# A change to a kernel

A Trainium2 kernel in raw Bass. Each change is traced through the code before it is run; then its result is given, and at the end why.

## The inputs

From the reference program:

~~~python
kernel_name = 'mk_audio_tower_d1_tok_audfeat768_r4_e4d5e6'
~~~

The reference program's inputs, by name, type and shape:

~~~text
x: float32 [128, 256, 192]
L0_tok_W_w: float32 [192, 192]
L0_tok_W_b: float32 [192]
L0_tok_b: float32 [192]
L0_tok_V_w: float32 [1, 192]
L0_tok_V_b: float32 [1]
L0_tok_P_w: float32 [192, 192]
L0_tok_P_b: float32 [192]
L0_attn_w_qkv: float32 [576, 192]
L0_attn_w_proj: float32 [192, 192]
L0_attn_b_proj: float32 [192]
L0_ffn_router_w: float32 [192, 4]
L0_ffn_router_b: float32 [4]
L0_ffn_w1: float32 [4, 192, 192]
L0_ffn_b1: float32 [4, 192]
L0_ffn_w2: float32 [4, 192, 192]
L0_ffn_b2: float32 [4, 192]
~~~

## The kernel

This version passes the check below. Parts that the changes do not touch are left out, as marked.

~~~python
import numpy as np
import concourse.bass as bass
from concourse import mybir
from contextlib import ExitStack
F32 = mybir.dt.float32
F16 = mybir.dt.float16
BF16 = mybir.dt.bfloat16
ALU = mybir.AluOpType
ACT = mybir.ActivationFunctionType
AX = mybir.AxisListType
C = 192
CA, CB = 128, 64
NT = 128
NP = 127
S = 256
HEADS, GRP, QUAD = 8, 2, 4
G8 = C // HEADS // 3
SCALE = float(C // HEADS) ** -0.5
# ... lines 19 to 24 left out
def seen(count):
    return max(count, 0) if isinstance(count, int) else count
def within(x, n):
    return not isinstance(x, int) or 0 <= x < n
# ... lines 29 to 38 left out
def setup(nc, t, dram):
    with ExitStack() as ctx:
        sb = lambda name, shape, dt: ctx.enter_context(nc.sbuf_tensor(name, shape, dt))
        sem = lambda name: ctx.enter_context(nc.semaphore(name))
# ... lines 43 to 52 left out
        loads += [(b2f[:, :], dram["b2"]),
# ... lines 54 to 56 left out
                  (t.brouter[:, :], dram["brouter"]), (t.b1[:, :], dram["b1"]),
# ... lines 58 to 90 left out
        def _(dve):
# ... lines 92 to 99 left out
            for name, _, a, b in splits:
                for src, k in ((a, 0), (b, 2)):
                    hi, lo = t.split[name][k], t.split[name][k + 1]
                    nc.vector.tensor_tensor(lo[:, :], src[:, :], hi[:, :], ALU.subtract)
            nc.vector.tensor_tensor(t.b2_lo[:, :], b2f[:, :], t.b2_hi[:, :], ALU.subtract)
def tokenize(nc, t, dram, NB):
    NG = NB // G
    with ExitStack() as ctx:
        sb = lambda name, shape, dt=F32: ctx.enter_context(nc.sbuf_tensor(name, shape, dt))
        ps = lambda name, shape, dt=F32: ctx.enter_context(nc.psum_tensor(name, shape, dt))
        sem = lambda name: ctx.enter_context(nc.semaphore(name))
# ... lines 111 to 114 left out
        score = sb("score", [128, 2, G, 4])
# ... lines 116 to 152 left out
        def _(sp):
            xt_d, xn_d = dram["xt"], dram["xn"]
            def load_xt(g, par):
                if within(g, NG):
                    sp.wait_ge(pe_a, seen(g * G - 4))
                    for dst, lo, hi in ((xt_a[:, par], 0, CA), (xt_b[0:CB, par], CA, C)):
                        src = xt_d[bass.ds(g, 1), :, lo:hi, :].rearrange("g b c s -> c (g b) s")
# ... lines 160 to 172 left out
        def _(pe):
            pe.wait_ge(ones, 3)
            def body(i, par, half):
                for k in range(G):
# ... lines 177 to 186 left out
                    if k == 0 and within(i - 1, NG):
                        pe.wait_ge(dve_score, seen(i * G))
                        nc.tensor.matmul(p_down[:, 0:2 * G], t.below[:, :], score[:, 1 - par, :, 0:2],
# ... lines 190 to 195 left out
                    if within(u, NB):
# ... lines 197 to 200 left out
                        for odd in range(2):
                            nc.tensor.matmul(pt[two][:, 0:128], xn[:, par, k, odd * C:odd * C + CA], band[:, two, odd, :],
                                             start=(odd == 0), stop=(odd == 1), skip_group_check=True)
                        for odd in range(2):
                            last = nc.tensor.matmul(pt[two][0:CB, 128:256], xn[:, par, k, odd * C + CA:(odd + 1) * C], band[:, two, odd, :],
                                                    start=(odd == 0), stop=(odd == 1), skip_group_check=True)
# ... lines 207 to 216 left out
        def _(act):
            def body(i, par, half):
                for k in range(G):
# ... lines 220 to 224 left out
                    if k == 1 and within(i - 1, NG):
                        act.wait_ge(dve_shifted, seen(i))
                        nc.scalar.activation(expo[:, :, :], shifted[:, :, :], ACT.Exp).then_inc(act_exp, 1)
# ... lines 228 to 239 left out
        def _(dve):
# ... lines 241 to 243 left out
            def softmax(i, par, step):
# ... lines 245 to 247 left out
                if step == 0:
                    dve.wait_ge(pe_down, seen(i))
                    nc.vector.tensor_copy(score[:, par, :, 2:4], p_down[:, 0:2 * G].rearrange("p (b l) -> p b l", l=2))\
                        .then_inc(dve_right, 1)
                    dve.wait_ge(dve_right, seen(i))
                    nc.vector.tensor_reduce(least[:, :], score[:, par, :, :], AX.X, ALU.max, negate=True).then_inc(dve_least, 1)
                    dve.wait_ge(dve_least, seen(i))
                    nc.vector.tensor_tensor(shifted[:, :, :], score[:, par, :, :],
                                            least[:, :].unsqueeze(2).broadcast_to([128, G, 4]), ALU.add).then_inc(dve_shifted, 1)
                elif step == 1:
                    dve.wait_ge(act_exp, seen(i))
                    nc.vector.tensor_reduce(total[:, :], expo[:, :, :], AX.X, ALU.add).then_inc(dve_total, 1)
# ... lines 260 to 268 left out
            def body(i, par, half):
                for k in range(G):
                    n, two = i * G + k, k % 2
                    if within(n, NB):
                        dve.wait_ge(act_tanh, seen(n + 1))
                        for odd in range(2):
                            last = nc.vector.tensor_tensor_reduce(out=tanhs[:, two, odd * C:(odd + 1) * C], in0=tanhs[:, two, odd * C:(odd + 1) * C],
                                                                  in1=t.vw[:, :], scale=1.0, scalar=t.vb[:, 0:1], op0=ALU.mult,
                                                                  op1=ALU.add, accum_out=score[:, par, k, odd:odd + 1])
# ... lines 278 to 287 left out
                            last = nc.vector.scalar_tensor_tensor(out=band[:, 1 - two, odd, :], in0=t.below[:, :],
                                                                  scalar=weight_up[:, up, kk, odd:odd + 1],
                                                                  in1=diag[:, 1 - two, odd, :], op0=ALU.mult, op1=ALU.add)
                        last.then_inc(dve_band, 1)
                    u = n - 2 * G - 1
                    if within(u, NB):
                        dve.wait_ge(act_h, seen(u + 1))
                        nc.vector.bn_stats(t.stats[:, bass.ds(u * 6, 6)], t.h[:, bass.ds(u * C, C)]).then_inc(dve_stats, 1)
            loop(dve, body)
        @block.gpsimd
        def _(pool):
            def body(i, par, half):
                for k in range(G):
                    n, two = i * G + k, k % 2
                    u = n - 2 * G + 1
                    if within(u, NB):
                        up, kk = (par, k + 1) if k < G - 1 else (1 - par, 0)
                        if k == G - 1:
                            pool.wait_ge(dve_weight, seen(i))
                        pool.wait_ge(dve_band, seen(u - 1))
                        nc.gpsimd.tensor_tensor(diag[:, 1 - two, :, :], t.ident[:, :].unsqueeze(1).broadcast_to([128, 2, 128]),
                                                weight[:, up, kk, 0:2].unsqueeze(2).broadcast_to([128, 2, 128]), ALU.mult)\
                            .then_inc(pool_diag, 1)
            loop(pool, body)
def norm_terms(nc, t, NB, name):
    with ExitStack() as ctx:
        sb = lambda n, shape: ctx.enter_context(nc.sbuf_tensor(name + n, shape, F32))
        step, var_made, root_made = (ctx.enter_context(nc.semaphore(name + n)) for n in ("step", "var_made", "root_made"))
        mean, gap, sq, var = (sb(x, [128, NB]) for x in ("mean", "gap", "sq", "var"))
        st = t.stats[:, 0:6 * NB].rearrange("p (b s) -> p b s", s=6)
        block = ctx.enter_context(nc.Block())
        @block.vector
        def _(dve):
            nc.vector.tensor_tensor(mean[:, :], st[:, :, 1], st[:, :, 4], ALU.add)
            nc.vector.tensor_tensor(gap[:, :], st[:, :, 1], st[:, :, 4], ALU.subtract)
            nc.vector.tensor_tensor(var[:, :], st[:, :, 2], st[:, :, 5], ALU.add).then_inc(step, 1)
            dve.wait_ge(step, 1)
            nc.vector.tensor_tensor(sq[:, :], gap[:, :], gap[:, :], ALU.mult)
            nc.vector.tensor_scalar(var[:, :], var[:, :], 1.0 / C, EPS, ALU.mult, ALU.add).then_inc(step, 1)
            dve.wait_ge(step, 2)
            nc.vector.scalar_tensor_tensor(out=var[:, :], in0=sq[:, :], scalar=0.25, in1=var[:, :],
                                           op0=ALU.mult, op1=ALU.add).then_inc(var_made, 1)
            dve.wait_ge(root_made, 1)
            nc.vector.scalar_tensor_tensor(out=t.shift[:, 0:NB], in0=mean[:, :], scalar=-0.5, in1=t.rstd[:, 0:NB],
                                           op0=ALU.mult, op1=ALU.mult)
        @block.gpsimd
        def _(pool):
            pool.wait_ge(var_made, 1)
            nc.gpsimd.tensor_tensor(t.rstd[:, 0:NB], var[:, :], t.half[:, 0:NB], ALU.pow).then_inc(root_made, 1)
def attend(nc, t, NB):
    with ExitStack() as ctx:
        sb = lambda name, shape, dt=F32: ctx.enter_context(nc.sbuf_tensor(name, shape, dt))
        ps = lambda name, shape, dt=F32: ctx.enter_context(nc.psum_tensor(name, shape, dt))
        sem = lambda name: ctx.enter_context(nc.semaphore(name))
        M = 3
        hn = sb("hn", [128, 256])
        x_hi = sb("x_hi", [128, 2, 128], F16)
        x_lo = sb("x_lo", [128, 128], F16)
        qn = sb("qn", [128, M, 3, HEADS, 32], F16)
        kn = sb("kn", [128, M, 3, HEADS, 32], F16)
        vn = sb("vn", [128, M, 3, HEADS, 32])
        kt = sb("kt", [128, M, GRP, 3, 128], F16)
        qt = sb("qt", [128, M, GRP, 2, 128], F16)
        qm = sb("qm", [128, M, GRP, 3, 128], F16)
        top4 = sb("top4", [128, M, HEADS, 4])
        top1 = sb("top1", [128, M, HEADS])
        probs = sb("probs", [128, HEADS, 768])
        ot = sb("ot", [128, 3, 128])
        inv = sb("att_inv", [128, GRP, 3, QUAD])
        att = sb("att", [128, 256])
        y_hi = sb("y_hi", [128, 2, 128], F16)
        y_lo = sb("y_lo", [128, 128], F16)
        p_max = [ps("p_max0", [128, 4, 128]), ps("p_max1", [128, 4, 128])]
        p_max5 = ps("p_max5", [128, 4, 128])
        p_s = [ps("p_s0", [128, 4, 128]), ps("p_s1", [128, 4, 128])]
        p_s5 = ps("p_s5", [128, 4, 128])
        p_o = ps("p_o", [128, 4, 128])
        p_x = ps("p_x", [128, 512])
        p_x16 = p_x[:, :].bitcast(F16)
        consts = sem("consts")
# ... lines 368 to 381 stand in the diff
        dve_inv = [sem(f"dve_inv{g}") for g in range(GRP)]
        dve_att = [sem(f"dve_att{g}") for g in range(GRP)]
        pe_att, act_y, dve_y = sem("pe_attt"), sem("act_y"), sem("dve_y")
        pe_proj, pool_bias, dve_h = sem("pe_proj"), sem("pool_bias"), sem("dve_h")
        dve_dup = sem("dve_dup")
        dve_st = sem("dve_st")
        block = ctx.enter_context(nc.Block())
        def loop(eng, body):
            for i in range(-3, 2):
                body(i, i % M)
            triples = (NB - 5) // M
            with eng.Fori(0, triples) as j:
                for r in range(M):
                    body(j * M + (2 + r), (2 + r) % M)
            for i in range(2 + M * triples, NB + 1):
                body(i, i % M)
        @block.tensor
        def _(pe):
            pe.wait_ge(consts, 3)
            wqkv, wproj = t.split["wqkv"], t.split["wproj"]
            last_reader = ((dve_lo, 2), (dve_qm[1], 0), (dve_qkn, 2), (act_kt, 2), (dve_qt, 2), (dve_qm[0], 1), (dve_y, -1), (dve_h, -1))
            def bank_read(i, s):
                while not isinstance(i, int) or i >= -3:
                    i, s = (i, s - 1) if s else (i - 1, HEADS - 1)
                    reader, d = last_reader[s]
                    if within(i + d, NB):
                        return reader, i + d + 1
                return consts, 0
            def shared(i, m, s):
                if s == 0 and within(i + 2, NB):
                    pe.wait_ge(act_ln, seen(i + 3))
                    pe.wait_ge(*bank_read(i, s))
                    nc.tensor.transpose(p_x[:, 0:128], hn[:, 0:128], t.ident[:, :])
                    nc.tensor.transpose(p_x[:, 128:256], hn[:, 128:256], t.ident[:, :]).then_inc(pe_hnt, 1)
                if s == 1 and within(i, NB):
                    pe.wait_ge(*bank_read(i, s))
                    q_with_max(i, m, 1)
                if s == 2 and within(i + 2, NB):
                    pe.wait_ge(dve_lo, seen(i + 3))
                    pe.wait_ge(*bank_read(i, s))
                    matmul_split(nc, p_x[:, :], (x_hi[:, 0, :], x_lo[:, :], x_hi[:, 1, :]),
                                 [w[:, :] for w in wqkv]).then_inc(pe_qkv, 1)
                if s == 3 and within(i + 2, NB):
                    pe.wait_ge(*bank_read(i, s))
                    b = (m + 2) % M
                    for g in range(GRP):
                        for kind in range(3):
                            o = g * 3 + kind
                            last = nc.tensor.transpose(p_x16[:, o * 128:(o + 1) * 128],
                                                       kn[:, b, kind, QUAD * g:QUAD * (g + 1), :].rearrange("p h d -> p (h d)"),
                                                       t.ident16[:, :])
                    last.then_inc(pe_kt, 1)
                if s == 4 and within(i + 2, NB):
                    pe.wait_ge(*bank_read(i, s))
                    b = (m + 2) % M
                    for g in range(GRP):
                        for kind in range(2):
                            o = g * 2 + kind
                            last = nc.tensor.transpose(p_x16[:, o * 128:(o + 1) * 128],
                                                       qn[:, b, kind, QUAD * g:QUAD * (g + 1), :].rearrange("p h d -> p (h d)"),
                                                       t.ident16[:, :])
                    last.then_inc(pe_qt, 1)
                if s == 5 and within(i + 1, NB):
                    pe.wait_ge(*bank_read(i, s))
                    q_with_max(i + 1, (m + 1) % M, 0)
                if s == 6 and within(i - 1, NB):
                    pe.wait_ge(*bank_read(i, s))
                    pe.wait_ge(dve_dup, seen(i))
                    nc.tensor.transpose(p_x[:, 0:128], att[:, 0:128], t.ident[:, :])
                    nc.tensor.transpose(p_x[:, 128:256], att[:, 128:256], t.ident[:, :]).then_inc(pe_att, 1)
                if s == 7 and within(i - 1, NB):
                    pe.wait_ge(*bank_read(i, s))
                    matmul_split(nc, p_x[:, 0:C], (y_hi[:, 0, :], y_lo[:, :], y_hi[:, 1, :]),
                                 [w[:, :] for w in wproj]).then_inc(pe_proj, 1)
            def q_with_max(b, m, g):
                pe.wait_ge(dve_m[g], seen(b + 1))
                for kind in range(3):
                    last = nc.tensor.transpose(p_x16[:, kind * 128:(kind + 1) * 128],
# ... lines 460 to 512 stand in the diff
                    blocks = (slice(0, 2), slice(0, 3, 2), slice(1, 3))[kind]
                    for j in range(QUAD):
                        h = QUAD * g + j
                        last = nc.tensor.matmul(p_o[32 * j:32 * j + 32, blocks, :], vn[0:NP, m, kind, h, :],
                                                probs[0:NP, h, kind * 256:(kind + 1) * 256].rearrange("p (x q) -> p x q", x=2),
                                                start=(kind == 0), stop=(kind == 2), skip_group_check=True)
                if half == 1:
                    last.then_inc(pe_o[g], 1)
            def outputs_back(b, g):
                pe.wait_ge(act_o[g], seen(b + 1))
                for x in range(3):
                    last = nc.tensor.transpose(p_o[:, x, :], ot[:, x, :], t.ident[:, :])
                last.then_inc(pe_on[g], 1)
# ... lines 526 to 532 stand in the diff
                        outputs_back(i - 1, 1)
                    if 4 <= s < 6 and within(i, NB):
                        outputs(i, m, 0, s - 4)
                    if s == 6 and within(i, NB):
                        outputs_back(i, 0)
            loop(pe, body)
        @block.scalar
        def _(act):
            def body(i, m):
                b2 = (m + 2) % M
                for s in range(HEADS):
                    if s == 0 and within(i + 2, NB):
                        act.wait_ge(pe_hnt, seen(i + 3))
                        act.wait_ge(pe_qkv, seen(i + 2))
                        nc.scalar.activation(x_hi[:, :, :], p_x[:, 0:256].rearrange("p (a n) -> p a n", a=2), ACT.Copy)\
                            .then_inc(act_hi, 1)
                    if s == 2 and within(i - 1, NB):
                        outputs_out(i - 1, 1)
                    if s == 2 and within(i + 2, NB):
                        act.wait_ge(pe_qkv, seen(i + 3))
                        nc.scalar.activation(qn[:, b2, 0:2, :, 0:G8],
                                             p_x[:, 0:128].rearrange("p (a h d) -> p a h d", a=2, d=G8), ACT.Copy)
                        nc.scalar.activation(kn[:, b2, :, :, 0:G8],
                                             p_x[:, 128:320].rearrange("p (a h d) -> p a h d", a=3, d=G8), ACT.Copy)\
                            .then_inc(act_high, 1)
                        nc.scalar.activation(vn[:, b2, :, :, 0:G8],
                                             p_x[:, 320:512].rearrange("p (a h d) -> p a h d", a=3, d=G8), ACT.Copy)\
                            .then_inc(act_v, 1)
                    if s == 3 and within(i + 2, NB):
                        act.wait_ge(pe_kt, seen(i + 3))
                        nc.scalar.activation(kt[:, b2, :, :, :].rearrange("p g k n -> p (g k n)"), p_x16[:, 0:768], ACT.Copy)\
                            .then_inc(act_kt, 1)
                    if s == 6 and within(i, NB):
                        outputs_out(i, 0)
                    if s == 6 and within(i - 1, NB):
# ... lines 568 to 575 stand in the diff
                        for o, lo, hi in ((0, 0, C), (C, CA, C)):
# ... lines 577 to 592 stand in the diff
                nc.scalar.activation(ot[:, :, :], p_o[:, 0:3, :], ACT.Copy).then_inc(act_o[g], 1)
            loop(act, body)
        @block.vector
        def _(dve):
            nc.vector.memset(qn[:, :, :, :, :].rearrange("p m k h d -> p (m k h d)"), 0.0).then_inc(dve_st, 1)
            nc.vector.memset(kn[:, :, :, :, :].rearrange("p m k h d -> p (m k h d)"), 0.0).then_inc(dve_st, 1)
            nc.vector.memset(vn[:, :, :, :, :].rearrange("p m k h d -> p (m k h d)"), 0.0).then_inc(dve_st, 1)
            dve.wait_ge(dve_st, 3)
            for m in range(M):
                nc.vector.memset(kn[:, m, :, :, 24:25], 1.0)
                last = nc.vector.memset(vn[:, m, :, :, G8:G8 + 1], 1.0)
            last.then_inc(consts, 3)
            def body(i, m):
                b2, b1 = (m + 2) % M, (m + 1) % M
                for s in range(HEADS):
                    if s == 0 and within(i + 2, NB):
                        dve.wait_ge(act_hi, seen(i + 3))
                        nc.vector.tensor_tensor(x_lo[:, :], p_x[:, 0:128], x_hi[:, 0, :], ALU.subtract)
                        nc.vector.tensor_tensor(x_hi[CB:128, 1, :], p_x[CB:128, 128:256], x_hi[CB:128, 1, :], ALU.subtract)\
                            .then_inc(dve_lo, 1)
                    if s == 1 and within(i, NB):
                        max_out(i, m, 1)
                    if s == 2 and within(i + 2, NB):
                        dve.wait_ge(act_v, seen(i + 3))
                        nc.vector.tensor_tensor(qn[:, b2, 0:2, :, 8:16].rearrange("p a h d -> p (a h) d"),
                                                p_x[:, 0:128].rearrange("p (a d) -> p a d", d=G8),
                                                qn[:, b2, 0:2, :, 0:8].rearrange("p a h d -> p (a h) d"), ALU.subtract)
                        nc.vector.tensor_tensor(kn[:, b2, :, :, 16:24].rearrange("p a h d -> p (a h) d"),
                                                p_x[:, 128:320].rearrange("p (a d) -> p a d", d=G8),
                                                kn[:, b2, :, :, 0:8].rearrange("p a h d -> p (a h) d"), ALU.subtract)
                        nc.vector.tensor_copy(kn[:, b2, :, :, 8:16], kn[:, b2, :, :, 0:8])
                        nc.vector.tensor_copy(qn[:, b2, 0:2, :, 16:24], qn[:, b2, 0:2, :, 0:8]).then_inc(dve_low, 1)
                        dve.wait_ge(dve_low, seen(i + 3))
                        nc.vector.tensor_copy(qn[:, b2, 2, :, 0:24], qn[:, b2, 1, :, 0:24]).then_inc(dve_qkn, 1)
                    if s == 3 and within(i - 1, NB):
                        normalize(i - 1, 1)
                    if s == 4 and within(i + 2, NB):
                        dve.wait_ge(pe_qt, seen(i + 3))
                        nc.vector.tensor_copy(qt[:, b2, :, :, :].rearrange("p g k n -> p (g k n)"), p_x16[:, 0:512]).then_inc(dve_qt, 1)
                    if s == 5 and within(i + 1, NB):
                        max_out(i + 1, b1, 0)
                    if s == 6 and within(i - 1, NB):
                        dve.wait_ge(act_y, seen(i))
                        nc.vector.tensor_tensor(y_lo[:, :], p_x[:, 0:128], y_hi[:, 0, :], ALU.subtract)
                        nc.vector.tensor_tensor(y_hi[CB:128, 1, :], p_x[CB:128, 128:256], y_hi[CB:128, 1, :], ALU.subtract)\
                            .then_inc(dve_y, 1)
                    if s == 7 and within(i, NB):
                        normalize(i, 0)
                    if s == 7 and within(i - 1, NB):
                        b = i - 1
                        dve.wait_ge(pe_proj, seen(i))
# ... lines 644 to 664 stand in the diff
                        last = nc.vector.tensor_tensor(qn[:, m, x, hs, 24], a, c, ALU.min)
                    last.then_inc(dve_m[g], 1)
            def max_out(b, m, g):
                dve.wait_ge(pe_qm[g], seen(b + 1))
                nc.vector.tensor_copy(qm[:, m, g, :, :].rearrange("p k n -> p (k n)"), p_x16[:, 0:384]).then_inc(dve_qm[g], 1)
            def normalize(b, g):
                dve.wait_ge(pe_on[g], seen(b + 1))
                on = p_o[:, 0:3, :].rearrange("p x (h d) -> p x h d", d=32)
                nc.vector.reciprocal(inv[:, g, :, :], on[:, :, :, G8]).then_inc(dve_inv[g], 1)
                dve.wait_ge(dve_inv[g], seen(b + 1))
                if g == 0:
                    dve.wait_ge(pe_att, seen(b))
                nc.vector.tensor_tensor(att[:, 0:C].rearrange("p (x h d) -> p x h d", x=3, d=G8)[:, :, QUAD * g:QUAD * (g + 1), :],
                                        on[:, :, :, 0:G8],
                                        inv[:, g, :, :].unsqueeze(3).broadcast_to([128, 3, QUAD, G8]), ALU.mult)\
                    .then_inc(dve_att[g], 1)
                if g == 1:
                    dve.wait_ge(dve_att[1], seen(b + 1))
                    nc.vector.tensor_copy(att[:, C:256], att[:, CA:C]).then_inc(dve_dup, 1)
            loop(dve, body)
        @block.gpsimd
        def _(pool):
            def body(i, m):
                if within(i + 3, NB):
                    b = i + 3
                    pool.wait_ge(act_ln, seen(i + 4))
                    nc.gpsimd.tensor_tensor(t.h[:, bass.ds(b * C, C)], t.h[:, bass.ds(b * C, C)], t.bproj[:, :], ALU.add)\
                        .then_inc(pool_bias, 1)
            loop(pool, body)
def feed_forward(nc, t, dram, NB):
    NG = NB // G
    NW = G * NT
    with ExitStack() as ctx:
        sb = lambda name, shape, dt=F32: ctx.enter_context(nc.sbuf_tensor(name, shape, dt))
        ps = lambda name, shape, dt=F32: ctx.enter_context(nc.psum_tensor(name, shape, dt))
        sem = lambda name: ctx.enter_context(nc.semaphore(name))
        hn = sb("f_hn", [128, 2, 256])
        res = sb("f_res", [128, 2, G, C])
        x_hi = sb("f_hi", [128, 2, 2, G, 128], F16)
        x_lo = sb("f_lo", [128, 2, G, 128], F16)
        logit = sb("logit", [128, G, NE])
        top = sb("top", [128, G])
        ranked = sb("ranked", [128, G, NE])
        best = sb("best", [128, G])
        pick = sb("pick", [128, G, 2, NE], F16)
        pick_t = sb("pick_t", [2 * NE, 2, G, 128], F16)
        gel = sb("gel", [128, HCH, NW])
        out_sb = sb("out_sb", [128, 2, G, C])
        p_t = [ps(f"f_t{i}", [128, 2, 128]) for i in range(2)]
        p_log = ps("f_log", [128, G, NE])
        p_pick = ps("f_pick", [128, 1024], F16)
        p_w = [ps(f"f_w{i}", [128, 512]) for i in range(2)]
        p_y = [ps(f"f_y{i}", [128, 512]) for i in range(2)]
        act_ln, pe_t, act_hi, dve_lo = sem("f_act_ln"), sem("f_pe_t"), sem("f_act_hi"), sem("f_dve_lo")
        pe_log, pool_res = sem("f_pe_log"), sem("f_pool_res")
        steps = [sem(f"f_pick{k}") for k in range(7)]
        dve_pick, pe_pick, dve_pt = sem("f_dve_pick"), sem("f_pe_pick"), sem("f_dve_pt")
        pe_w = [sem(f"f_pe_w{c}") for c in range(HCH)]
        act_g = [sem(f"f_act_g{c}") for c in range(HCH)]
        pe_y, dve_y = sem("f_pe_y"), sem("f_dve_y")
        stored = [sem("stored_even"), sem("stored_odd")]
        block = ctx.enter_context(nc.Block())
        def loop(eng, body):
            for i in range(-1, 3):
                body(i, i % 2, i // 2)
            pairs = (NG - 1 - 3) // 2
            with eng.Fori(0, pairs) as j:
                body(j * 2 + 3, 1, j + 1)
                body(j * 2 + 4, 0, j + 2)
            for i in range(3 + 2 * pairs, NG):
                body(i, i % 2, i // 2)
        @block.tensor
        def _(pe):
            w1, wr = t.split["w1"], t.split["wrouter"]
            def rows_t(i, par, k):
                g, n = i + 1, (i + 1) * G + k
                if not within(g, NG):
                    return
                pe.wait_ge(act_ln, seen(n + 1))
                pe.wait_ge(dve_lo, seen(n - 1))
# ... lines 745 to 804 left out
        def _(act):
            def norm(i, k):
                n = (i + 1) * G + k
                if within(i + 1, NG):
                    act.wait_ge(pe_t, seen(n - 1))
                    act.wait_ge(pool_res, seen(n - 1))
                    for o, lo, hi in ((0, 0, C), (C, CA, C)):
                        last = nc.scalar.activation(hn[:, k % 2, o:o + hi - lo], t.h[:, bass.ds(n * C + lo, hi - lo)], ACT.Identity,
                                                    scale=t.rstd[:, bass.ds(n, 1)], bias=t.shift[:, bass.ds(n, 1)])
# ... lines 814 to 821 left out
            def body(i, par, half):
                for c in range(HCH):
                    if c < G:
                        norm(i, c)
                    if within(i, NG):
                        act.wait_ge(pe_w[c], seen(i + 1))
                        act.wait_ge(pe_y, seen(i * G))
                        nc.scalar.activation(gel[:, c, :], p_w[c % 2][:, :], ACT.Gelu, bias=t.b1[:, c:c + 1]).then_inc(act_g[c], 1)
# ... lines 830 to 833 left out
        def _(dve):
# ... lines 835 to 841 left out
            def choose(i):
# ... lines 843 to 848 left out
                nc.vector.tensor_reduce(top[:, :], logit[:, :, :], AX.X, ALU.max).then_inc(steps[1], 1)
# ... lines 850 to 855 left out
                nc.vector.tensor_reduce(best[:, :], ranked[:, :, :], AX.X, ALU.max).then_inc(steps[4], 1)
# ... lines 857 to 894 left out
        def _(sp):
            def body(i, par, half):
                if within(i, NG):
                    sp.wait_ge(dve_y, seen(i * G + G))
                    dst = dram["out"][bass.ds(i, 1), :, :, :].rearrange("g b p d -> p (g b) d")
                    sp.dma_start(dst, out_sb[0:NP, par, :, :]).then_inc(stored[par], 16)
# ... lines 901 to 903 left out
def audio_tower(nc, dram, NB):
    t = Tensors()
    with ExitStack() as ctx:
# ... lines 907 to 920 left out
        t.b1 = sb("b1", [128, HCH])
# ... lines 922 to 932 left out
def kernel(x, L0_tok_W_w, L0_tok_W_b, L0_tok_b, L0_tok_V_w, L0_tok_V_b, L0_tok_P_w, L0_tok_P_b,
# ... lines 934 to 938 left out
    NB = x.shape[0]
# ... lines 940 to 946 left out
    w = np.asarray(L0_attn_w_qkv).reshape(3, HEADS, 3, G8, C).transpose(4, 0, 2, 1, 3).reshape(C, 3 * C)
# ... lines 948 to 953 left out
    arr["b1"] = np.asarray(L0_ffn_b1).reshape(HCH, 128).T
# ... lines 955 to 959 left out
    dram = {n: nc.dram_tensor("in_" + n, a.shape, mybir.dt.from_np(a.dtype), kind="ExternalInput").ap() for n, a in arr.items()}
    dram["out"] = nc.dram_tensor("out", (NB // G, G, NP, C), F32, kind="ExternalOutput").ap()
    audio_tower(nc, dram, NB)
    r = run_bass_kernel_spmd(nc, [{"in_" + n: a for n, a in arr.items()}], core_ids=[0])
    return r.results[0]["out"].reshape(NB, NP, C)
~~~

## The check

Each version is built for the chip and then run in the instruction-level simulator with its race detector on. The run must end, and the outputs must be finite and agree with the reference within bounds. A version can fail by a data race, a semaphore race, a deadlock, NaN or inf, wrong values, a read of memory that it has not written, or a refusal by the build. The simulator fills memory that was never written with NaN and refuses most reads of bytes that still belong to an earlier tile. The race detector takes semaphore waits and drains, with what follows from them, as order. Queue order serves between TensorE's matmuls and transposes, except in the row-tile case below; on another engine it does not order a compute instruction's write after an earlier compute instruction's read, whatever the distance. It also counts as data races, when nothing orders them, two engines on one PSUM bank and 32-partition quadrant, reads included; two matmuls from different row tiles of one tiling mode into one bank and quadrant; and two Pool instructions in which different Q7 cores both read or both write the same 16 partitions, the cores being counted from each operand's start partition. A wait on an engine's compute instruction covers its earlier compute instructions. Most reads of SBUF or PSUM bytes last written under another tensor's name are refused, padding included.

## Change 1, to the kernel above

~~~diff
--- before.py
+++ after.py
@@ -368,14 +368,12 @@
         act_ln, pe_hnt, act_hi, dve_lo = sem("act_ln"), sem("pe_hnt"), sem("act_hi"), sem("dve_lo")
         pe_qkv, act_high, act_v, dve_low, dve_qkn = sem("pe_qkv"), sem("act_high"), sem("act_v"), sem("dve_low"), sem("dve_qkn")
         pe_kt, act_kt, pe_qt, dve_qt = sem("pe_kt"), sem("act_kt"), sem("pe_qt"), sem("dve_qt")
-        pe_max = [sem(f"pe_max{h}") for h in range(HEADS)]
-        dve_max = [sem(f"dve_max{h}") for h in range(HEADS)]
-        dve_max5 = [sem(f"dve_max5{g}") for g in range(GRP)]
+        pe_max, dve_max0, dve_max1, dve_max5 = sem("pe_max"), sem("dve_max0"), sem("dve_max1"), sem("dve_max5")
+        pe_max5, pe_s5 = sem("pe_max5"), sem("pe_s5")
         dve_m = [sem(f"dve_m{g}") for g in range(GRP)]
         pe_qm = [sem(f"pe_qm{g}") for g in range(GRP)]
         dve_qm = [sem(f"dve_qm{g}") for g in range(GRP)]
-        pe_s = [sem(f"pe_s{h}") for h in range(HEADS)]
-        act_e = [sem(f"act_e{h}") for h in range(HEADS)]
+        pe_s, act_e0, act_e1, act_e5 = sem("pe_s"), sem("act_e0"), sem("act_e1"), sem("act_e5")
         pe_o = [sem(f"pe_o{g}") for g in range(GRP)]
         act_o = [sem(f"act_o{g}") for g in range(GRP)]
         pe_on = [sem(f"pe_on{g}") for g in range(GRP)]
@@ -460,53 +458,57 @@
                                                qn[:, m, kind, QUAD * g:QUAD * (g + 1), :].rearrange("p h d -> p (h d)"),
                                                t.ident16[:, :])
                 last.then_inc(pe_qm[g], 1)
-            def products(i, m, s):
+            def products(i, m, u):
                 b, b1, m1 = i, i + 1, (m + 1) % M
-                has_s, has_m = within(b, NB), within(b1, NB)
-                g = s // QUAD
-                if has_s:
-                    r = slice(32 * (s % QUAD), 32 * (s % QUAD) + 32)
-                    k, q = kt[r, m, g], qm[r, m, g]
+                g, lo = u // 2, 2 * (u % 2)
+                strip = lambda j, n: slice(32 * j, 32 * j + n)
+                s_a = s_b = m_c = m_d = None
+                if within(b, NB):
+                    s_a, s_b = ((kt[strip(j, 32), m, g], qm[strip(j, 32), m, g]) for j in (lo, lo + 1))
+                if within(b1, NB):
+                    m_c, m_d = ((kt[strip(j, 24), m1, g], qt[strip(j, 24), m1, g]) for j in (2 - lo, 3 - lo))
+                def score(o, x, kind, cols):
+                    k, q = x
+                    return nc.tensor.matmul(o, k[:, kind, :], q[:, cols, :], start=True, stop=True, skip_group_check=True)
+                def maximum(o, x, kind, cols):
+                    k, q = x
+                    return nc.tensor.matmul(o, q[:, kind, :], k[:, cols, :], start=True, stop=True, skip_group_check=True)
+                if s_a:
                     pe.wait_ge(dve_qm[g], seen(b + 1))
-                    if s >= 2:
-                        pe.wait_ge(act_e[s - 2], seen(b + 1))
-                    else:
-                        pe.wait_ge(act_e[s + 6], seen(b))
-                    nc.tensor.matmul(p_s[s % 2][:, 0:2, :], k[:, 0, :], q[:, 0:2, :], start=True, stop=True, skip_group_check=True)
-                if has_m:
-                    hd = s ^ 2
-                    r1 = slice(32 * (hd % QUAD), 32 * (hd % QUAD) + 24)
-                    k1, q1 = kt[r1, m1, g], qt[r1, m1, g]
+                    pe.wait_ge(act_e5, seen(4 * b + u))
+                    score(p_s5[:, 0:2, :], s_a, 2, slice(1, 3)).then_inc(pe_s5, 1)
+                    pe.wait_ge(act_e1, seen(4 * b + u))
+                    score(p_s[1][:, 0:2, :], s_b, 0, slice(0, 2))
+                if m_c:
                     pe.wait_ge(dve_qt, seen(b1 + 1))
                     pe.wait_ge(act_kt, seen(b1 + 1))
-                    if s >= 2:
-                        pe.wait_ge(dve_max[s - 2], seen(b1 + 1))
+                    if u % 2 == 0:
+                        pe.wait_ge(dve_max5, seen(2 * b1 + g))
                     else:
-                        pe.wait_ge(dve_max[s + 6], seen(b1))
-                    nc.tensor.matmul(p_max[s % 2][:, 0:2, :], q1[:, 0, :], k1[:, 0:2, :], start=True, stop=True, skip_group_check=True)
-                if has_s:
-                    nc.tensor.matmul(p_s[s % 2][:, 2:4, :], k[:, 1, :], q[:, 0:3:2, :], start=True, stop=True, skip_group_check=True)
-                if has_m:
-                    nc.tensor.matmul(p_max[s % 2][:, 2:4, :], q1[:, 1, :], k1[:, 0:2, :], start=True, stop=True, skip_group_check=True)
-                if has_s:
-                    if s % 2 == 0:
-                        pe.wait_ge(act_e[s - 1] if s else act_e[7], seen(b + 1 if s else b))
-                    else:
-                        pe.wait_ge(pe_s[s - 1], seen(b + 1))
-                    o = 2 * (s % 2)
-                    nc.tensor.matmul(p_s5[:, o:o + 2, :], k[:, 2, :], q[:, 1:3, :], start=True, stop=True, skip_group_check=True)\
-                        .then_inc(pe_s[s], 1)
-                if has_m:
-                    if s % QUAD == 0:
-                        pe.wait_ge(dve_max5[1 - g], seen(b1 + g))
-                    else:
-                        pe.wait_ge(pe_max[s - 1], seen(b1 + 1))
-                    nc.tensor.matmul(p_max5[:, hd % QUAD, :], q1[:, 1, :], k1[:, 2, :], start=True, stop=True, skip_group_check=True)\
-                        .then_inc(pe_max[s], 1)
+                        pe.wait_ge(pe_max, seen(4 * b1 + u))
+                    maximum(p_max5[:, 2 - lo, :], m_c, 1, slice(2, 3)).then_inc(pe_max5, 1)
+                    pe.wait_ge(dve_max1, seen(4 * b1 + u))
+                    maximum(p_max[1][:, 0:2, :], m_d, 0, slice(0, 2))
+                if s_a:
+                    pe.wait_ge(act_e0, seen(4 * b + u))
+                    score(p_s[0][:, 0:2, :], s_a, 0, slice(0, 2))
+                    score(p_s[1][:, 2:4, :], s_b, 1, slice(0, 3, 2))
+                if m_c:
+                    pe.wait_ge(dve_max0, seen(4 * b1 + u))
+                    maximum(p_max[0][:, 0:2, :], m_c, 0, slice(0, 2))
+                    maximum(p_max[1][:, 2:4, :], m_d, 1, slice(0, 2))
+                if s_a:
+                    score(p_s[0][:, 2:4, :], s_a, 1, slice(0, 3, 2))
+                    pe.wait_ge(pe_s5, seen(4 * b + u + 1))
+                    score(p_s5[:, 2:4, :], s_b, 2, slice(1, 3)).then_inc(pe_s, 1)
+                if m_c:
+                    maximum(p_max[0][:, 2:4, :], m_c, 1, slice(0, 2))
+                    pe.wait_ge(pe_max5, seen(4 * b1 + u + 1))
+                    maximum(p_max5[:, 3 - lo, :], m_d, 1, slice(2, 3)).then_inc(pe_max, 1)
             def outputs(b, m, g, half):
                 kinds = ((0, 1), (2,))[half]
                 if half == 0:
-                    pe.wait_ge(act_e[QUAD * g + 3], seen(b + 1))
+                    pe.wait_ge(act_e0, seen(4 * b + 2 * g + 2))
                     pe.wait_ge(act_v, seen(b + 1))
                     pe.wait_ge(dve_att[1 - g], seen(b + g))
                 for kind in kinds:
@@ -526,7 +528,8 @@
             def body(i, m):
                 for s in range(HEADS):
                     shared(i, m, s)
-                    products(i, m, s)
+                    if s % 2 == 0:
+                        products(i, m, s // 2)
                     if s < 2 and within(i - 1, NB):
                         outputs(i - 1, (m - 1) % M, 1, s)
                     if s == 2 and within(i - 1, NB):
@@ -568,8 +571,8 @@
                         act.wait_ge(pe_att, seen(i))
                         nc.scalar.activation(y_hi[:, :, :], p_x[:, 0:256].rearrange("p (a n) -> p a n", a=2), ACT.Copy)\
                             .then_inc(act_y, 1)
-                    if within(i, NB):
-                        exponentials(i, s)
+                    if within(i, NB) and s % 2 == 0:
+                        exponentials(i, s // 2)
                     if s == 7 and within(i + 3, NB):
                         b = i + 3
                         act.wait_ge(pe_hnt, seen(i + 3))
@@ -577,16 +580,16 @@
                             last = nc.scalar.activation(hn[:, o:o + hi - lo], t.h[:, bass.ds(b * C + lo, hi - lo)], ACT.Identity,
                                                         scale=t.rstd[:, bass.ds(b, 1)], bias=t.shift[:, bass.ds(b, 1)])
                         last.then_inc(act_ln, 1)
-            def exponentials(b, h):
-                act.wait_ge(pe_s[h], seen(b + 1))
-                act.wait_ge(pe_o[h // QUAD], seen(b))
-                one = nc.scalar.activation(probs[:, h, 0:512], p_s[h % 2][:, :, :].rearrange("p x n -> p (x n)"), ACT.Exp, scale=SCALE)
-                if h % 2 == 0:
-                    one.then_inc(act_e[h], 1)
-                else:
-                    nc.scalar.activation(probs[:, h - 1:h + 1, 512:768],
-                                         p_s5[:, :, :].rearrange("p (h x) n -> p h (x n)", h=2), ACT.Exp, scale=SCALE)\
-                        .then_inc(act_e[h], 1)
+            def exponentials(b, u):
+                h = 2 * u
+                act.wait_ge(pe_s, seen(4 * b + u + 1))
+                act.wait_ge(pe_o[u // 2], seen(b))
+                nc.scalar.activation(probs[:, h:h + 2, 512:768],
+                                     p_s5[:, :, :].rearrange("p (h x) n -> p h (x n)", h=2), ACT.Exp, scale=SCALE).then_inc(act_e5, 1)
+                nc.scalar.activation(probs[:, h + 1, 0:512], p_s[1][:, :, :].rearrange("p x n -> p (x n)"), ACT.Exp, scale=SCALE)\
+                    .then_inc(act_e1, 1)
+                nc.scalar.activation(probs[:, h, 0:512], p_s[0][:, :, :].rearrange("p x n -> p (x n)"), ACT.Exp, scale=SCALE)\
+                    .then_inc(act_e0, 1)
             def outputs_out(b, g):
                 act.wait_ge(pe_o[g], seen(b + 1))
                 act.wait_ge(pe_on[1 - g], seen(b + g))
@@ -644,21 +647,22 @@
                         dve.wait_ge(pool_bias, seen(i))
                         nc.vector.tensor_tensor(t.h[:, bass.ds(b * C, C)], p_x[:, 0:C], t.h[:, bass.ds(b * C, C)], ALU.add)\
                             .then_inc(dve_h, 1)
-                    if within(i + 1, NB):
-                        row_maxima(i + 1, b1, s)
+                    if within(i + 1, NB) and s % 2 == 0:
+                        row_maxima(i + 1, b1, s // 2)
                     if s == 7 and within(i - 1, NB):
                         b = i - 1
                         dve.wait_ge(dve_h, seen(i))
                         nc.vector.bn_stats(t.stats[:, bass.ds(b * 6, 6)], t.h[:, bass.ds(b * C, C)])
-            def row_maxima(b, m, h):
-                g = h // QUAD
-                dve.wait_ge(pe_max[h], seen(b + 1))
-                nc.vector.tensor_reduce(top4[:, m, h ^ 2, :], p_max[h % 2][:, :, 0:NP], AX.X, ALU.max, negate=True).then_inc(dve_max[h], 1)
-                if h % QUAD == QUAD - 1:
+            def row_maxima(b, m, u):
+                g, c = u // 2, (2 * u) ^ 2
+                dve.wait_ge(pe_max, seen(4 * b + u + 1))
+                nc.vector.tensor_reduce(top4[:, m, c + 1, :], p_max[1][:, :, 0:NP], AX.X, ALU.max, negate=True).then_inc(dve_max1, 1)
+                nc.vector.tensor_reduce(top4[:, m, c, :], p_max[0][:, :, 0:NP], AX.X, ALU.max, negate=True).then_inc(dve_max0, 1)
+                if u % 2 == 1:
                     hs = slice(QUAD * g, QUAD * (g + 1))
-                    nc.vector.tensor_reduce(top1[:, m, hs], p_max5[:, :, 0:NP], AX.X, ALU.max, negate=True).then_inc(dve_max5[g], 1)
-                    dve.wait_ge(dve_max[h], seen(b + 1))
-                    dve.wait_ge(dve_max5[g], seen(b + 1))
+                    nc.vector.tensor_reduce(top1[:, m, hs], p_max5[:, :, 0:NP], AX.X, ALU.max, negate=True).then_inc(dve_max5, 1)
+                    dve.wait_ge(dve_max0, seen(4 * b + u + 1))
+                    dve.wait_ge(dve_max5, seen(2 * b + g + 1))
                     for x, a, c in ((0, top4[:, m, hs, 0], top4[:, m, hs, 1]),
                                     (1, top4[:, m, hs, 2], top1[:, m, hs]),
                                     (2, top4[:, m, hs, 3], top1[:, m, hs])):
~~~

### Trace

1. The hunks, in order.
 - Semaphores: the lists `pe_max[h]`, `dve_max[h]`, `dve_max5[g]`, `pe_s[h]`, `act_e[h]` become the single counters `pe_max`, `dve_max0/1`, `dve_max5`, `pe_s`, `act_e0/1/5`, plus new `pe_max5`, `pe_s5`.
 - `products` now handles a pair u = 0..3 of heads. It touches banks `p_s[0]`, `p_s[1]`, `p_s5`, `p_max[0]`, `p_max[1]`, `p_max5`.
 - `outputs` waits on `act_e0` at 4b+2g+2.
 - The PE loop calls `products` on even s; ACT calls `exponentials` on even s; DVE calls `row_maxima` on even s.
 - `exponentials` has three activations and `row_maxima` two or three reductions.

2. Heads and strips. With u=0, g=0 and lo=0: s_a is strip 0, s_b strip 1, m_c strip 2, m_d strip 3. With u=1, lo=2: scores use strips 2,3 and maxima 0,1. So c=(2u)^2 gives 2,0,6,4; c%4 = 2-lo, and g of c equals u//2. `p_max[0]` holds m_c, which is head c, and `top4[:, m, c, :]` reads `p_max[0]`. These agree. `p_max5` slots 2-lo and 3-lo are head%4, matching `top1[:, m, hs]`. Scores: `p_s[0]` is head h=2u, `p_s[1]` is h+1, and `p_s5` columns 0:2 and 2:4 are h and h+1. The reads agree.

3. Are two row tiles ever put into one bank with no completed wait? `p_s[1]` gets s_b twice (same strip); `p_s[0]` gets s_a twice; `p_max[0]` m_c only; `p_max[1]` m_d only. `p_s5` gets s_a and later s_b: `pe.wait_ge(pe_s5, seen(4 * b + u + 1))` stands between, and the increment sits on the s_a matmul. `p_max5` gets m_c and later m_d, with `pe.wait_ge(pe_max5, seen(4 * b1 + u + 1))` between. Across units: at odd u, the m_c write to `p_max5` follows m_d of u-1, and `pe.wait_ge(pe_max, seen(4 * b1 + u))` waits for exactly that matmul, count 4*b1+u. At even u, `dve_max5` at 2*b1+g waits for the reduction of the previous group. For b1=0: u=0 gives 0, u=2 gives 1. This closes.

4. Do `p_s` writes wait for their readers? Before `p_s5`, `act_e5` ≥ 4b+u, which is all earlier units; `p_s[1]` waits `act_e1` and `p_s[0]` waits `act_e0`, at the same count. Before the first unit the value is 0. The second write into each bank rests on the same wait. `p_max[1]` waits `dve_max1`, `p_max[0]` waits `dve_max0`, at 4*b1+u. `p_max5` at odd u is not read by DVE until after that unit. This closes.

5. Does `pe_s` cover every score matmul of the unit? It is on the last s_b matmul, after both halves of `p_s[0]` and `p_s[1]`. The Trainium skill's TensorE page says matmuls complete in program order, so `pe_s` ≥ 4b+u+1 covers them. `pe_max` is on the last maximum, after both halves of `p_max[0]` and `p_max[1]`.

6. Are the counters race-free? Each is incremented by one engine: `pe_s5`, `pe_max5`, `pe_s`, `pe_max` by PE; `act_e*` by ACT; `dve_max*` by DVE. Per-block increments are 4 for `dve_max0/1` and `act_e*`, and 2 for `dve_max5`, so the counts match for all b. Nothing clears them. A semaphore race therefore needs unordered increments, and each counter's increments run in one queue.

7. `probs` write-after-read. `exponentials` waits `pe_o[u // 2]` ≥ b, so the outputs of block b-1 for that group are done. `outputs(b,·,g)` waits `act_e0` ≥ 4b+2g+2, i.e. units 2g and 2g+1. `act_e0` is on the last of the three activations, and a wait on an engine's compute instruction covers its earlier compute instructions, so `act_e1` and `act_e5` of that unit are in. This closes.

8. Deadlock: is anything now needed earlier than it is made? PE at iteration i, s=0: `shared`, then `products(i,0)` needs `dve_qm[0]` ≥ i+1, from `max_out(i,·,0)` at DVE s=5 of iteration i-1. At s=4: `products(i,2)` needs `dve_qm[1]` ≥ i+1, from `max_out(i,m,1)` at DVE s=1, fed by `q_with_max(i,m,1)` at PE s=1. That needs `dve_m[1]` ≥ i+1.

9. `dve_m[g]` of block i+1 comes from `row_maxima(i+1, u odd)`. Group 0 is u=1, at DVE s=2 of iteration i; PE's `q_with_max(i+1, 0)` is at s=5, with `products(i,1)` issued at PE s=2. Group 1 is u=3, at DVE s=6, and PE needs it at s=1 of iteration i+1. DVE's s=6 first waits `act_y`, fed by ACT s=6 from `pe_att` at PE s=6 in `shared`, before `products(i,3)`. Consistent.

10. Does PE at u block on ACT lagging? `products(i,u)` waits `act_e5` ≥ 4i+u, from `exponentials(i,u-1)` at s=2u-2. ACT at s=2 runs `outputs_out(i-1,1)` first, needing `pe_o[1]` from `outputs(i-1,·,1,1)` at PE s=1, before PE s=2. ACT `exponentials(i,0)` waits `pe_o[0]` ≥ i, from `outputs(i-1,0,1)` at PE s=5 of iteration i-1. `exponentials(i,2)` at ACT s=4 waits `pe_o[1]` ≥ i, from PE s=1. Fine.

11. `outputs(i,m,0,0)` at PE s=4 needs `act_e0` ≥ 4i+2, from unit 1 at ACT s=2, with `products(i,1)` at PE s=2. At PE s=4 `products(i,2)` precedes it, needing `act_e*` ≥ 4i+2. ACT at s=2 also waits `pe_qkv` ≥ i+3, made in PE's `shared` s=2, before `products`. ACT s=3 waits `pe_kt`, PE s=3. Then `outputs(i-1,·,1,0)` at PE s=0 needs `act_e0` ≥ 4(i-1)+4, from ACT s=6 of i-1. `dve_att[0]` ≥ i comes from `normalize(i-1,0)` at DVE s=7 of i-1, fed by `pe_on[0]` from `outputs_back` at PE s=6 and `act_o[0]` from ACT s=6's `outputs_out(i,0)`, issued before ACT's `exponentials`. Fine.

12. Does `products(i,0)` lead `kt` and `qt` readiness? It needs `dve_qt` ≥ i+2, i.e. block i+1, made at iteration i-1, s=4. `act_kt` likewise. At the first trips, i=-1: `m_c` is active with b1=0, and `s_a` is None because `within(-1, NB)` fails. In the Fori, `i` is symbolic, and `within` returns True. `m1` is computed from an integer m.

13. Operand reuse: are `kt`, `qt` slots (M=3) overwritten while read? `act_kt` writes block i+2 in slot (i+2)%3 = (i-1)%3 at ACT s=3 of iteration i, after `pe_kt` ≥ i+3 from PE s=3. All `products(i-1, ·)` precede that on PE, so they are covered. `qt` is written after `pe_qt` at s=4 likewise. `qm[m, g]` is written for b by `max_out` after `pe_qm[g]` ≥ b+1, later than `products(b-3)`. Ordered.

14. `top4`, `top1` on DVE. `tensor_tensor(... ALU.min)` in `row_maxima` reads `top4[:, m, hs]`, heads written by units 2g and 2g+1. `dve.wait_ge(dve_max0, seen(4 * b + u + 1))` covers unit u's c; head c+1 came earlier in the queue, and `dve_max1` precedes, so it is covered. `top1` is covered by `dve_max5`. The next writes to `top4` slot m come three blocks on; `dve_m[g]` reaches PE at `q_with_max`, and DVE's later wait on `pe_qm[g]` orders these reads before it.

15. `qn[:, m, x, hs, 24]` is written at DVE s=2 for block i+1, g=0; the ACT or DVE writes at s=2 touch slot i+2. The old readers were PE transposes of three blocks earlier, covered by DVE's waits on `pe_qm[g]` and `pe_max`. PE's group-1 transpose at s=1 of block i is another slot. Fine.

16. PSUM bank conflicts among engines. `p_s5` is read by ACT under `pe_s`, and PE's next write waits `act_e5`. `p_max5` read at odd u: PE's next write at even u waits `dve_max5` 2*b1+g; for u=2 this is 2*b1+1, which counts group 0's reduction. For u=0 of the next block, 2*(b1+1) counts both. Good.

17. Did the old waits carry anything else? `bank_read` uses `p_x` semaphores `dve_qm`, `act_kt` and so on, none renamed. `dve_att` and `act_v` remain. No surviving printed line names `act_e[...]`. `score(p_s5[:, 0:2, :], s_a, 2, slice(1, 3))` writes 256 columns, one bank or less. The operands have 32 rows for `score` and 24 for `maximum`, both as before; k, q slices share start strips.

18. `vn` and the end of the run: at i=NB only `outputs(NB-1, 1)` runs; `act_e0` reaches 4NB, and the wait is 4(NB-1)+4. Closed.

19. Weighing: no fault is found. The riskiest new access is the second row tile's write into `p_s5`, closed by `pe.wait_ge(pe_s5, seen(4 * b + u + 1))`, and next `p_max5` at odd u, closed by the `pe_max` wait. The forecast is that the version passes.

Verdict before the run: it passes the check (chance of passing: 81 in 100).

### Result

The version passed the check. It also gave the right result on a Trainium2 chip.

## Why change 1 passed

A near version failed with a data race:

~~~text
PsumBankConflict: PSUM bank conflict (core 0): PE WRITE(p_max5) and the earlier PE WRITE(p_max5) both use PSUM bank 2, partitions 0-31, and nothing orders them: the earlier instruction is PE instruction #1364 and engine PE is only synchronized with PE instructions through #1361. PSUM collision: two Tensor Engine matmuls from different row tiles (stationary operands at SBUF partitions 64 and 96, tiling mode 32x128) write the same PSUM bank quadrant (partitions 0-127 and 0-127) without ordering. The PE array runs different row tiles of one tiling mode concurrently; on trn2 this is NRT error 1004 (PSUM_COLLISION) at 4 or more fp32 columns per matmul and silently wrong sums at 1-2 columns.
[cut]
~~~

From that version to this one:

~~~diff
--- before.py
+++ after.py
@@ -370,4 +370,5 @@
         pe_kt, act_kt, pe_qt, dve_qt = sem("pe_kt"), sem("act_kt"), sem("pe_qt"), sem("dve_qt")
         pe_max, dve_max0, dve_max1, dve_max5 = sem("pe_max"), sem("dve_max0"), sem("dve_max1"), sem("dve_max5")
+        pe_max5, pe_s5 = sem("pe_max5"), sem("pe_s5")
         dve_m = [sem(f"dve_m{g}") for g in range(GRP)]
         pe_qm = [sem(f"pe_qm{g}") for g in range(GRP)]
@@ -476,5 +477,5 @@
                     pe.wait_ge(dve_qm[g], seen(b + 1))
                     pe.wait_ge(act_e5, seen(4 * b + u))
-                    score(p_s5[:, 0:2, :], s_a, 2, slice(1, 3))
+                    score(p_s5[:, 0:2, :], s_a, 2, slice(1, 3)).then_inc(pe_s5, 1)
                     pe.wait_ge(act_e1, seen(4 * b + u))
                     score(p_s[1][:, 0:2, :], s_b, 0, slice(0, 2))
@@ -484,5 +485,7 @@
                     if u % 2 == 0:
                         pe.wait_ge(dve_max5, seen(2 * b1 + g))
-                    maximum(p_max5[:, 2 - lo, :], m_c, 1, slice(2, 3))
+                    else:
+                        pe.wait_ge(pe_max, seen(4 * b1 + u))
+                    maximum(p_max5[:, 2 - lo, :], m_c, 1, slice(2, 3)).then_inc(pe_max5, 1)
                     pe.wait_ge(dve_max1, seen(4 * b1 + u))
                     maximum(p_max[1][:, 0:2, :], m_d, 0, slice(0, 2))
@@ -497,7 +500,9 @@
                 if s_a:
                     score(p_s[0][:, 2:4, :], s_a, 1, slice(0, 3, 2))
+                    pe.wait_ge(pe_s5, seen(4 * b + u + 1))
                     score(p_s5[:, 2:4, :], s_b, 2, slice(1, 3)).then_inc(pe_s, 1)
                 if m_c:
                     maximum(p_max[0][:, 2:4, :], m_c, 1, slice(0, 2))
+                    pe.wait_ge(pe_max5, seen(4 * b1 + u + 1))
                     maximum(p_max5[:, 3 - lo, :], m_d, 1, slice(2, 3)).then_inc(pe_max, 1)
             def outputs(b, m, g, half):
~~~

The easiest place to break it is the fifth-product banks. Each unit writes `p_s5` and `p_max5` from two row tiles: `s_a` and `s_b`, then `m_c` and `m_d`. Queue order does not serve between row tiles of one tiling mode that write one bank and quadrant. The rule is in the check and the message. The Trainium skill's PSUM page agrees: two TensorE writes from different row tiles of one tiling mode into one bank and quadrant collide when nothing orders them.

The near version had no `pe_max5`. Its message names two writes of `p_max5` with stationary operands at partitions 64 and 96. Those are strips 2 and 3, so `m_c` and `m_d` of a unit with `lo` equal to 0. PE is synchronized only through #1361, while the earlier write is #1364. Likely this is the first unit at i = -1, where `s_a` is None and only maxima run.

The passing version adds `.then_inc(pe_max5, 1)` on the first write and `pe.wait_ge(pe_max5, seen(4 * b1 + u + 1))` before the second. Two sibling places get the same care. `pe_s5` orders the two `p_s5` writes. At odd u, `pe.wait_ge(pe_max, seen(4 * b1 + u))` orders `m_c` behind the previous unit's `m_d`, because DVE has not yet read the bank there. No run shows those two failing alone.

The other four banks take one strip per unit, and `act_e0`, `act_e1`, `dve_max0` and `dve_max1` order the units.

The trace in hindsight. Step 3 decided it: it found both pairs of row tiles in one bank, the odd-u crossing between units, and the wait for each. Step 4 supplied the reader waits that also order `p_s5`, `p_s` and `p_max` from unit to unit.

Step 18 is false in "at i=NB only `outputs(NB-1, 1)` runs". At i = NB the condition `within(i - 1, NB)` also admits `outputs_back(i - 1, 1)`, the `att` transposes at s = 6 and the `wproj` product at s = 7. Its count holds: 4(NB-1)+4 is 4NB.

Step 15 is incomplete in its list of old readers. The s = 4 transposes of the same block, one iteration before the write, also read column 24 of `qn` for kinds 0 and 1. The wait on `pe_max` in `row_maxima` covers them, since PE issues them before that block's maxima.

The result settles the deadlock doubts of steps 8 to 11 and the slot reuse of steps 13 to 15 for this build. The chip run, separately, gave right values.

To carry over. When matmuls on different row strips of one tiling mode are regrouped and share a PSUM bank and quadrant, check every successive pair of writes from different strips into that bank, inside a unit and across units, for a semaphore wait on the earlier matmul or on a reader that waited for it, or for an explicit drain.
